# A change to a kernel

A Trainium2 kernel in Tile for eight cores. Each change is traced through the code before it is run; then its result is given, and at the end why.

## The reference

~~~python
import numpy as np
import jax
import jax.numpy as jnp
def _softmax(x, axis=-1):
    return jax.nn.softmax(x, axis=axis)
def _gelu(x):
    return jax.nn.gelu(x, approximate=True)
def _silu(x):
    return jax.nn.silu(x)
def _sigmoid(x):
    return jax.nn.sigmoid(x)
def _layernorm(x, axis=-1, eps=1e-05):
    m = jnp.mean(x, axis=axis, keepdims=True)
    v = jnp.var(x, axis=axis, keepdims=True)
    return (x - m) / jnp.sqrt(v + eps)
def _scatter_add(tgt, idx, src, axis=0):
    return tgt.at[idx].add(src)
def _segment_sum(src, seg, n):
    return jax.ops.segment_sum(src, seg, n)
kernel_name = 'mk_seq_preln_d1_jaxref_r4_9e9750'
def setup_float32(seed: int=0):
    np.random.seed(seed)
    _w = jnp.asarray
    def _L0_attn_setup():
        import jax, jax.numpy as jnp
        import numpy as np
        EPS = 1e-08
        def rms_norm_multihead(x, weight):
            x32 = x.astype(jnp.float32)
            normed = x32 * jax.lax.rsqrt(jnp.mean(x32 * x32, axis=-1, keepdims=True) + EPS)
            return normed.astype(x.dtype) * weight
        key = jax.random.key(0)
        k0, k1, k2 = jax.random.split(key, 3)
        B, L, D, H = (2, 256, 256, 16)
        d = D // H
        X = jax.random.normal(k0, (B, L, D), dtype=jnp.float32)
        Wq = jax.random.normal(k1, (D, D), dtype=jnp.float32) * 0.02
        Wv = jax.random.normal(k2, (D, D), dtype=jnp.float32) * 0.02
        q_norm_w = jnp.ones((H, d), dtype=jnp.float32)
        v_norm_w = jnp.ones((H, d), dtype=jnp.float32)
        return {'X': X, 'Wq': Wq, 'Wv': Wv, 'q_norm_w': q_norm_w, 'v_norm_w': v_norm_w}
    _L0_attn_in = _L0_attn_setup()
    def _L0_ffn_setup():
        import jax, jax.numpy as jnp
        import numpy as np
        TOP_K = 4
        CAP_FACTOR = 4
        def swiglu(x, w1, w2, w3):
            return jax.nn.silu(x @ w1) * (x @ w3) @ w2
        key = jax.random.key(0)
        ks = jax.random.split(key, 8)
        B, S, D, H, E = (2, 512, 256, 128, 32)
        Hs = 2 * H
        sd = lambda *sh: 1.0 / np.sqrt(sh[-2])
        x = jax.random.normal(ks[0], (B, S, D), dtype=jnp.float32)
        Wg = jax.random.normal(ks[1], (D, E), dtype=jnp.float32) * (1.0 / np.sqrt(D))
        W1 = jax.random.normal(ks[2], (E, D, H), dtype=jnp.float32) * (1.0 / np.sqrt(D))
        W3 = jax.random.normal(ks[3], (E, D, H), dtype=jnp.float32) * (1.0 / np.sqrt(D))
        W2 = jax.random.normal(ks[4], (E, H, D), dtype=jnp.float32) * (1.0 / np.sqrt(H))
        Ws1 = jax.random.normal(ks[5], (D, Hs), dtype=jnp.float32) * (1.0 / np.sqrt(D))
        Ws3 = jax.random.normal(ks[6], (D, Hs), dtype=jnp.float32) * (1.0 / np.sqrt(D))
        Ws2 = jax.random.normal(ks[7], (Hs, D), dtype=jnp.float32) * (1.0 / np.sqrt(Hs))
        return {'x': x, 'Wg': Wg, 'W1': W1, 'W2': W2, 'W3': W3, 'Ws1': Ws1, 'Ws2': Ws2, 'Ws3': Ws3}
    _L0_ffn_in = _L0_ffn_setup()
    _d = {'L0_attn_X': _L0_attn_in['X'], 'L0_attn_Wq': _L0_attn_in['Wq'], 'L0_attn_Wv': _L0_attn_in['Wv'], 'L0_attn_q_norm_w': _L0_attn_in['q_norm_w'], 'L0_attn_v_norm_w': _L0_attn_in['v_norm_w'], 'L0_ffn_Wg': _L0_ffn_in['Wg'], 'L0_ffn_W1': _L0_ffn_in['W1'], 'L0_ffn_W2': _L0_ffn_in['W2'], 'L0_ffn_W3': _L0_ffn_in['W3'], 'L0_ffn_Ws1': _L0_ffn_in['Ws1'], 'L0_ffn_Ws2': _L0_ffn_in['Ws2'], 'L0_ffn_Ws3': _L0_ffn_in['Ws3']}
    _x0 = _d['L0_attn_X']
    _d['L0_attn_X'] = jax.random.normal(jax.random.fold_in(jax.random.key(0), 1), (2, 2048, 256), dtype=_x0.dtype)
    del _x0
    return _d
def reference_float32(L0_attn_X, L0_attn_Wq, L0_attn_Wv, L0_attn_q_norm_w, L0_attn_v_norm_w, L0_ffn_Wg, L0_ffn_W1, L0_ffn_W2, L0_ffn_W3, L0_ffn_Ws1, L0_ffn_Ws2, L0_ffn_Ws3):
    def _L0_attn_ref(X, Wq, Wv, q_norm_w, v_norm_w):
        import jax, jax.numpy as jnp
        import numpy as np
        EPS = 1e-08
        def rms_norm_multihead(x, weight):
            x32 = x.astype(jnp.float32)
            normed = x32 * jax.lax.rsqrt(jnp.mean(x32 * x32, axis=-1, keepdims=True) + EPS)
            return normed.astype(x.dtype) * weight
        B, L, D = X.shape
        H, d = q_norm_w.shape
        K = X.reshape(B, L, H, d)
        Q = rms_norm_multihead((X @ Wq.T).reshape(B, L, H, d), q_norm_w)
        V = rms_norm_multihead((X @ Wv.T).reshape(B, L, H, d), v_norm_w)
        W = jnp.cumsum(jnp.einsum('blhd,blhe->blhde', K, V), axis=1)
        out = jnp.einsum('blhd,blhde->blhe', Q, W).reshape(B, L, D)
        return out
    def _L0_ffn_ref(x, Wg, W1, W2, W3, Ws1, Ws2, Ws3):
        import jax, jax.numpy as jnp
        import numpy as np
        TOP_K = 4
        CAP_FACTOR = 4
        def swiglu(x, w1, w2, w3):
            return jax.nn.silu(x @ w1) * (x @ w3) @ w2
        B, S, D = x.shape
        E = Wg.shape[1]
        T = B * S
        xf = x.reshape(T, D)
        scores = jax.nn.softmax(xf @ Wg, axis=-1)
        weights, indices = jax.lax.top_k(scores, TOP_K)
        P = T * TOP_K
        pair_expert = indices.reshape(-1)
        pair_token = jnp.repeat(jnp.arange(T), TOP_K)
        pair_weight = weights.reshape(-1).astype(xf.dtype)
        C = CAP_FACTOR * P // E
        y = jnp.zeros_like(xf)
        for e in range(E):
            pos = jnp.nonzero(pair_expert == e, size=C, fill_value=P)[0]
            valid = pos < P
            safe = jnp.minimum(pos, P - 1)
            tok = jnp.where(valid, pair_token[safe], 0)
            w = jnp.where(valid, pair_weight[safe], 0.0)
            xg = xf[tok]
            out = swiglu(xg, W1[e], W2[e], W3[e]) * w[:, None]
            y = y.at[tok].add(out)
        z = swiglu(xf, Ws1, Ws2, Ws3)
        return (y + z).reshape(B, S, D)
    x = L0_attn_X
    x = x + _L0_attn_ref(_layernorm(x, axis=-1), L0_attn_Wq, L0_attn_Wv, L0_attn_q_norm_w, L0_attn_v_norm_w)
    x = x + _L0_ffn_ref(_layernorm(x, axis=-1), L0_ffn_Wg, L0_ffn_W1, L0_ffn_W2, L0_ffn_W3, L0_ffn_Ws1, L0_ffn_Ws2, L0_ffn_Ws3)
    return x
_drawn_inputs = setup_float32
def setup_float32(seed=0):
    import zlib
    import numpy as np
    out = dict(_drawn_inputs(seed))
    spreads = {'L0_attn_q_norm_w': (1.0, 0.2), 'L0_attn_v_norm_w': (1.0, 0.2)}
    factors = {'L0_ffn_Wg': 8.0,
     'L0_ffn_W1': 8.0,
     'L0_ffn_W2': 8.0,
     'L0_ffn_W3': 8.0,
     'L0_ffn_Ws1': 8.0,
     'L0_ffn_Ws2': 8.0,
     'L0_ffn_Ws3': 8.0}
    for name, (base, spread) in spreads.items():
        noise = np.random.default_rng([zlib.crc32(name.encode()), seed]).standard_normal(out[name].shape)
        drawn = base * np.exp(spread * noise) if base else spread * noise
        out[name] = jnp.asarray(drawn.astype(out[name].dtype))
    for name, factor in factors.items():
        out[name] = (out[name] * factor).astype(out[name].dtype)
    return out
def setup_inputs():
    return {k: jnp.asarray(v).astype(jnp.bfloat16) for k, v in setup_float32(0).items()}
def reference(**inputs):
    out = reference_float32(**{k: v.astype(jnp.float32) for k, v in inputs.items()})
    return jax.tree.map(lambda v: v.astype(jnp.bfloat16), out)
~~~

## The kernel

This version passes the check below.

~~~python
import contextlib
import numpy as np
import ml_dtypes
import concourse.bass as bass
import concourse.tile as tile
from concourse import mybir
from concourse.libnrt import PhysicalAddress, get_dma_mask_from_physical, logical_to_physical_core_id
F32 = mybir.dt.float32
BF = mybir.dt.bfloat16
ACTF = mybir.ActivationFunctionType
ALU = mybir.AluOpType
AX = mybir.AxisListType
GROUPS = [list(range(8))]
E = 32
CAP = 2048.0
CJ = 32
def input_shard_spec():
    return {"L0_attn_X": ("core_a", ("core_b", "hbm"), None)}
def _consts():
    p = np.arange(128)
    ident = np.eye(128)
    causal = (p[:, None] <= p[None, :]).astype(np.float64)
    strict = (p[:, None] < p[None, :]).astype(np.float64)
    bd = (p[:, None] // 16 == p[None, :] // 16).astype(np.float64)
    ones = np.ones((128, 128))
    even = ((p // 16) % 2 == 0).astype(np.float64)[:, None]
    hsel = np.zeros((128, 32))
    hsel[p, p // 16] = 1.0
    hsel[p, 16 + 8 + p // 16] = 1.0
    a = np.concatenate([ident, bd, hsel, even, 1 - even], axis=1)
    b = np.concatenate([causal, strict, ones], axis=1)
    cm = np.zeros((8, 128, 16), np.float32)
    for me in range(8):
        for r in range(8):
            cm[me, :, r] = float(r < me and r // 4 == me // 4)
            cm[me, :, 8 + r] = float(r < me)
    return a.astype(ml_dtypes.bfloat16), b.astype(ml_dtypes.bfloat16), cm.reshape(8 * 128, 16)
def MASK(src, dst):
    return get_dma_mask_from_physical(src, dst)
def kernel(tc: tile.TileContext, ins: dict, outs: list) -> None:
    nc = tc.nc
    x_in = ins["L0_attn_X"]
    out_rows = outs[0][:, :, :].rearrange("b l d -> (b l) d")
    ca_np, cb_np, cm_np = _consts()
    ca_d = nc.inline_tensor(ca_np, name="ca_d")
    cb_d = nc.inline_tensor(cb_np, name="cb_d")
    cm_d = nc.inline_tensor(cm_np, name="cm_d")
    PE, ACT, DVE, POOL, SP = (mybir.EngineType.PE, mybir.EngineType.Activation, mybir.EngineType.DVE,
                              mybir.EngineType.Pool, mybir.EngineType.SP)
    with contextlib.ExitStack() as st:
        big = st.enter_context(tc.sbuf_pool(name="big", bufs=1))
        wk = st.enter_context(tc.sbuf_pool(name="wk", bufs=3))
        ps = st.enter_context(tc.psum_pool(name="ps", bufs=4))
        def pw(shape, dt=F32):
            return ps.tile(shape, dt, name="w", tag="w", bufs=4)
        def pyt(shape, dt=F32):
            return ps.tile(shape, dt, name="y", tag="y", bufs=2)
        nc.scalar.preload_act_table_set("natural_log_exp_and_others")
        x = big.tile([128, 4, 256], BF, name="x")
        xr = x_in[0, :, :].rearrange("(t p) d -> p t d", p=128)
        for h in range(2):
            nc.sync.dma_start(out=x[:, 2 * h:2 * h + 2, :], in_=xr[:, 2 * h:2 * h + 2, :])
        ca = big.tile([128, ca_np.shape[1]], BF, name="ca")
        cb = big.tile([128, cb_np.shape[1]], BF, name="cb")
        wq = big.tile([128, 2, 256], BF, name="wq")
        wv = big.tile([128, 2, 256], BF, name="wv")
        qwc = big.tile([128, 2], BF, name="qwc")
        vwb = big.tile([128, 256], BF, name="vwb")
        cm = big.tile([128, 16], F32, name="cm")
        wg = big.tile([128, 2, E], BF, name="wg")
        ws1 = big.tile([128, 2, 256], BF, name="ws1")
        ws3 = big.tile([128, 2, 256], BF, name="ws3")
        ws2 = big.tile([128, 2, 256], BF, name="ws2")
        nc.scalar.dma_start(out=ca[:], in_=ca_d[:, :])
        nc.sync.dma_start(out=wv[:], in_=ins["L0_attn_Wv"][:, :].rearrange("(c p) d -> p c d", p=128))
        nc.scalar.dma_start(out=vwb[:], in_=ins["L0_attn_v_norm_w"][:, :].flatten().partition_broadcast(128))
        nc.scalar.dma_start(out=qwc[:], in_=ins["L0_attn_q_norm_w"][:, :].flatten().rearrange("(c p) -> p c", p=128))
        nc.sync.dma_start(out=wq[:], in_=ins["L0_attn_Wq"][:, :].rearrange("(c p) d -> p c d", p=128))
        pid = nc.sync.partition_id()
        nc.sync.dma_start(out=cm[:], in_=cm_d[bass.ds(pid * 128, 128), :])
        NU = 4
        wall = big.tile([128, 3, E, 256], BF, name="wall")
        wts = [wall[:, :, 8 * u:8 * u + 8, :] for u in range(NU)]
        def load_weights(u, k):
            es = slice(8 * u, 8 * u + 8)
            if k < 2:
                nc.sync.dma_start(out=wts[u][:, k, :, :].rearrange("p e (c h) -> p e c h", c=2),
                                  in_=ins["L0_ffn_W" + "13"[k]][es, :, :].rearrange("e (p c) h -> p e c h", c=2))
            else:
                nc.sync.dma_start(out=wts[u][:, 2, :, :], in_=ins["L0_ffn_W2"][es, :, :].rearrange("e p d -> p e d"))
        wload = [(u, k) for u in range(NU) for k in range(3)]
        EARLY = 4
        for (u, k) in wload[:EARLY]:
            load_weights(u, k)
            if (u, k) == (0, 0):
                nc.sync.dma_start(out=cb[:], in_=cb_d[:, :])
        def load_rest():
            nc.sync.dma_start(out=wg[:], in_=ins["L0_ffn_Wg"][:, :].rearrange("(p c) e -> p c e", c=2))
            nc.sync.dma_start(out=ws1[:], in_=ins["L0_ffn_Ws1"][:, :].rearrange("(p c) h -> p c h", c=2))
            nc.sync.dma_start(out=ws3[:], in_=ins["L0_ffn_Ws3"][:, :].rearrange("(p c) h -> p c h", c=2))
            nc.sync.dma_start(out=ws2[:], in_=ins["L0_ffn_Ws2"][:, :].rearrange("(c p) d -> p c d", p=128))
            for (u, k) in wload[EARLY:]:
                load_weights(u, k)
        ident = ca[:, 0:128]
        bd = ca[:, 128:256]
        hsel = [ca[:, 256 + 16 * c:272 + 16 * c] for c in range(2)]
        even = ca[:, 288:289]
        odd = ca[:, 289:290]
        causal = cb[:, 0:128]
        strict = cb[:, 128:256]
        ones = cb[:, 256:384]
        st.enter_context(tc.manual_schedule(engines={PE, ACT, DVE, POOL, SP}))
        every = big.tile([128, 8, 32], BF, name="every")
        coll1 = tc.collective(replica_groups=GROUPS, shared_outs=[every[:]], sems=1)
        cc1 = coll1.__enter__()
        zer = big.tile([128, 512], BF, name="zer")
        nc.vector.memset(zer[:], 0.0)
        eps = big.tile([128, 2], F32, name="eps")
        nc.vector.memset(eps[:, 0:1], 1e-5)
        nc.vector.memset(eps[:, 1:2], 1e-8)
        pwm = pw([128, 512])
        for _ in range(9):
            nc.tensor.matmul(pwm[:], lhsT=zer[:, 0:128], rhs=zer[:], start=True, stop=True)
        iota = big.tile([128, 4, CJ, 8], BF, name="iota")
        nc.gpsimd.iota(iota[:], pattern=[[0, 4], [1, CJ], [0, 8]], base=1, channel_multiplier=0,
                       allow_small_or_imprecise_dtypes=True)
        vwq = big.tile([128, 2, 128], BF, name="vwq")
        qeo = big.tile([128, 2, 2], F32, name="qeo")
        cmI = big.tile([128, 8, 128], BF, name="cmI")
        nc.gpsimd.tensor_tensor(out=qeo[:, :, 0], in0=qwc[:], in1=even.to_broadcast([128, 2]), op=ALU.mult)
        nc.gpsimd.tensor_tensor(out=qeo[:, :, 1], in0=qwc[:], in1=odd.to_broadcast([128, 2]), op=ALU.mult)
        stats = big.tile([128, 2, 4, 6], F32, name="stats")
        mv = big.tile([128, 2, 4, 2], F32, name="mv")
        rs = big.tile([128, 2, 4], F32, name="rs")
        nb = big.tile([128, 2, 4], F32, name="nb")
        def ln_stats(i, src, t):
            nc.vector.bn_stats(out=stats[:, i, t, :], in_=src[:, t, :])
            nc.vector.bn_aggr(out=mv[:, i, t, :], in_=stats[:, i, t, :])
        def rsqrt(dst, src, e, scale=1.0):
            nc.scalar.activation(out=dst, in_=src, func=ACTF.Ln, bias=eps[:, e:e + 1], scale=scale)
            nc.scalar.activation(out=dst, in_=dst, func=ACTF.Exp, scale=-0.5)
        def ln_rstd(i, hf):
            hs = slice(2 * hf, 2 * hf + 2)
            rsqrt(rs[:, i, hs], mv[:, i, hs, 1], 0)
        def ln_apply(i, src, dst, t, eng):
            if eng == "v":
                nc.vector.tensor_scalar(out=dst[:, t, :], in0=src[:, t, :], scalar1=mv[:, i, t, 0:1],
                                        scalar2=rs[:, i, t:t + 1], op0=ALU.subtract, op1=ALU.mult)
            else:
                nc.vector.scalar_tensor_tensor(out=nb[:, i, t:t + 1], in0=mv[:, i, t, 0:1], scalar=-1.0,
                                               in1=rs[:, i, t:t + 1], op0=ALU.mult, op1=ALU.mult)
                nc.scalar.activation(out=dst[:, t, :], in_=src[:, t, :], func=ACTF.Identity,
                                     scale=rs[:, i, t:t + 1], bias=nb[:, i, t:t + 1])
        def cp(eng, out, in_):
            if eng == "v":
                return nc.vector.tensor_copy(out=out, in_=in_)
            return nc.scalar.copy(out=out, in_=in_)
        xn = big.tile([128, 4, 256], BF, name="xn")
        wvT = big.tile([128, 2, 256], BF, name="wvT")
        wvs = big.tile([128, 2, 256], BF, name="wvs")
        wqT = big.tile([128, 2, 256], BF, name="wqT")
        xnT = big.tile([128, 2, 512], BF, name="xnT")
        qT = big.tile([128, 2, 512], BF, name="qT")
        sqT = big.tile([128, 2, 512], BF, name="sqT")
        kT = [big.tile([128, 2, 512], BF, name=f"kT{i}") for i in range(2)]
        vn = big.tile([128, 4, 256], BF, name="vn")
        rv = big.tile([128, 2, 32], F32, name="rv")
        rmsq = big.tile([128, 4, 16], F32, name="rmsq")
        rq = big.tile([128, 4, 16], F32, name="rq")
        xr = big.tile([128, 4, 256], BF, name="xr")
        Lb = [None] + [big.tile([128, 2, 128], BF, name=f"Lb{t}") for t in range(1, 4)]
        Sbd = big.tile([128, 2, 128], BF, name="Sbd")
        mine = big.tile([128, 32], BF, name="mine")
        x1 = big.tile([128, 4, 256], F32, name="x1")
        xf = big.tile([128, 4, 256], BF, name="xf")
        xfT = big.tile([128, 2, 512], BF, name="xfT")
        def flip_weight(w, wT):
            pt = pw([128, 2, 256], BF)
            for c in range(2):
                for o in range(2):
                    nc.tensor.transpose(pt[:, c, o * 128:(o + 1) * 128], w[:, o, c * 128:(c + 1) * 128], ident)
            nc.scalar.copy(out=wT[:], in_=pt[:])
        def transposes(src, hf, strided):
            pt = pw([128, 2, 256], BF)
            for c in range(2):
                for tt in range(2):
                    t = 2 * hf + tt
                    sl = src[:, t, c::2] if strided else src[:, t, c * 128:(c + 1) * 128]
                    nc.tensor.transpose(pt[:, c, tt * 128:(tt + 1) * 128], sl, ident)
            return pt
        def projT(wT, hf, alloc):
            p = alloc([128, 2, 256])
            for c in range(2):
                for k in range(2):
                    nc.tensor.matmul(p[:, c, :], lhsT=wT[:, k, c * 128:(c + 1) * 128],
                                     rhs=xnT[:, k, hf * 256:(hf + 1) * 256], start=(k == 0), stop=(k == 1))
            return p
        def pot(shape, dt=F32):
            return ps.tile(shape, dt, name="o", tag="o", bufs=2)
        for t in (0, 1):
            ln_stats(0, x, t)
        ln_rstd(0, 0)
        nc.vector.bn_stats(out=stats[:, 0, 2, :], in_=x[:, 2, :])
        nc.vector.bn_stats(out=stats[:, 0, 3, :], in_=x[:, 3, :])
        ln_apply(0, x, xn, 0, "v")
        ln_apply(0, x, xn, 1, "v")
        for t in (2, 3):
            nc.vector.bn_aggr(out=mv[:, 0, t, :], in_=stats[:, 0, t, :])
        ln_rstd(0, 1)
        flip_weight(wv, wvT)
        nc.gpsimd.tensor_tensor(out=wvs[:], in0=wvT[:], in1=vwb[:].unsqueeze(1).to_broadcast([128, 2, 256]),
                                op=ALU.mult)
        pt = transposes(xn, 0, False)
        cp("v", xnT[:, :, 0:256], pt[:])
        ln_apply(0, x, xn, 2, "v")
        ln_apply(0, x, xn, 3, "v")
        pt = transposes(xn, 1, False)
        cp("v", xnT[:, :, 256:512], pt[:])
        flip_weight(wq, wqT)
        for c in range(2):
            nc.gpsimd.tensor_tensor(out=vwq[:, c, :], in0=bd, in1=qwc[:, c:c + 1].to_broadcast([128, 128]), op=ALU.mult)
        nc.gpsimd.tensor_tensor(out=cmI[:], in0=ident.unsqueeze(1).to_broadcast([128, 8, 128]),
                                in1=cm[:, 0:8].unsqueeze(2).to_broadcast([128, 8, 128]), op=ALU.mult)
        sqv, pv = [], []
        for hf in range(2):
            p = projT(wvT, hf, pw)
            sq = wk.tile([128, 2, 256], BF, name="sq")
            nc.scalar.activation(out=sq[:], in_=p[:], func=ACTF.Square)
            sqv.append(sq)
        for c in range(2):
            for i in range(2):
                nc.vector.tensor_scalar(out=kT[i][:, c, :], in0=xnT[:, c, :], scalar1=qeo[:, c, i:i + 1],
                                        scalar2=None, op0=ALU.mult)
        for hf in range(2):
            p = pw([128, 2, 256])
            for tt in range(2):
                t = 2 * hf + tt
                for c in range(2):
                    nc.tensor.matmul(p[:, tt, :], lhsT=xnT[:, c, t * 128:(t + 1) * 128], rhs=wvs[:, c, :],
                                     start=(c == 0), stop=(c == 1))
            pv.append(p)
            pss = pyt([128, 2, 16])
            for tt in range(2):
                for c in range(2):
                    nc.tensor.matmul(pss[:, tt, :], lhsT=sqv[hf][:, c, tt * 128:(tt + 1) * 128], rhs=hsel[c],
                                     start=(c == 0), stop=(c == 1), skip_group_check=True)
            rsqrt(rv[:, hf, :], pss[:].rearrange("p t h -> p (t h)"), 1, 1.0 / 16)
        pq = [projT(wqT, hf, pot) for hf in range(2)]
        for hf in range(2):
            nc.scalar.copy(out=qT[:, :, hf * 256:(hf + 1) * 256], in_=pq[hf][:])
        for hf in range(2):
            nc.vector.tensor_tensor(
                out=vn[:, 2 * hf:2 * hf + 2, :].rearrange("p t (h d) -> p (t h) d", d=16),
                in0=pv[hf][:].rearrange("p t (h d) -> p (t h) d", d=16),
                in1=rv[:, hf, :].unsqueeze(2).to_broadcast([128, 32, 16]), op=ALU.mult)
        def state(n, alloc):
            pS = alloc([128, 2, 128])
            for t in range(n):
                for c in range(2):
                    nc.tensor.matmul(pS[:, c, :], lhsT=xn[:, t, c * 128:(c + 1) * 128],
                                     rhs=vn[:, t, c * 128:(c + 1) * 128], start=(t == 0 and c == 0),
                                     stop=(t == n - 1), skip_group_check=True)
            return pS
        def square_q(i):
            sl = slice(i * 256, (i + 1) * 256)
            nc.vector.tensor_tensor(out=sqT[:, :, sl], in0=qT[:, :, sl], in1=qT[:, :, sl], op=ALU.mult)
        def query_scale_mm():
            for t in range(4):
                for c in range(2):
                    nc.tensor.matmul(psq[:, t, :], lhsT=sqT[:, c, t * 128:(t + 1) * 128], rhs=hsel[c],
                                     start=(c == 0), stop=(c == 1), skip_group_check=True)
        ats, pas = {}, {}
        KEEP_WARM = ()
        def scores(k):
            score_mm(k)
            raw_mask(k)
        def fill(n):
            pf = pw([128, 512])
            for _ in range(n):
                nc.tensor.matmul(pf[:], lhsT=zer[:, 0:128], rhs=zer[:], start=True, stop=True)
        def score_mm(k):
            tp, kk = divmod(k, 8)
            c, g = divmod(kk, 4)
            pa = pw([128, 4, 128])
            if k in KEEP_WARM:
                nc.tensor.matmul(pa[:], lhsT=zer[:, 0:128], rhs=zer[:], start=True, stop=True, skip_group_check=True)
            for j in range(4):
                t, par = tp * 2 + j // 2, j % 2
                nc.tensor.matmul(pa[:, j, :],
                                 lhsT=kT[par][g * 32:(g + 1) * 32, c, t * 128:(t + 1) * 128],
                                 rhs=qT[g * 32:(g + 1) * 32, c, t * 128:(t + 1) * 128],
                                 start=True, stop=True, skip_group_check=True)
            pas[k] = pa
        def dve_mask(k):
            at = ats[k] = wk.tile([128, 4, 128], BF, name="at", bufs=14)
            nc.vector.tensor_tensor(out=at[:], in0=pas[k][:], in1=causal.unsqueeze(1).to_broadcast([128, 4, 128]),
                                    op=ALU.mult)
        def raw_mask(k):
            at = ats[k] = wk.tile([128, 4, 128], BF, name="at", bufs=14)
            raw = wk.tile([128, 4, 128], BF, name="raw", bufs=6)
            nc.scalar.copy(out=raw[:], in_=pas[k][:])
            nc.gpsimd.affine_select(out=at[:], in_=raw[:], pattern=[[0, 4], [1, 128]], base=0,
                                    channel_multiplier=-1, compare_op=ALU.is_ge, fill=0.0)
        def intra(k):
            tp, kk = divmod(k, 8)
            c, g = divmod(kk, 4)
            for j in range(4):
                t, h = tp * 2 + j // 2, c * 8 + g * 2 + j % 2
                nc.tensor.matmul(po[t][:, h * 16:(h + 1) * 16], lhsT=ats[k][:, j, :],
                                 rhs=vn[:, t, h * 16:(h + 1) * 16], start=False, stop=False, skip_group_check=True)
        def inter(t, S):
            for c in range(2):
                nc.tensor.matmul(po[t][:, c * 128:(c + 1) * 128], lhsT=qT[:, c, t * 128:(t + 1) * 128],
                                 rhs=S[:, c, :], start=False, stop=False, skip_group_check=True)
        def local_state(n):
            pS = state(n, pyt)
            nc.vector.tensor_tensor(out=Lb[n][:], in0=pS[:], in1=vwq[:], op=ALU.mult)
        po2 = [pot([128, 2, 256]) for _ in range(2)]
        po = [po2[t // 2][:, t % 2, :] for t in range(4)]
        def clear(i, n=1):
            for _ in range(n):
                nc.tensor.matmul(po2[i][:], lhsT=zer[:, 0:128], rhs=zer[:], start=True, stop=False,
                                 skip_group_check=True)
        psq = pyt([128, 4, 16])
        square_q(0)
        scores(0)
        score_mm(1)
        dve_mask(1)
        square_q(1)
        scores(2)
        pS = state(4, pyt)
        clear(0)
        scores(3)
        score_mm(4)
        query_scale_mm()
        tot = wk.tile([128, 2, 128], F32, name="tot", bufs=1)
        nc.vector.tensor_tensor(out=tot[:], in0=pS[:], in1=vwq[:], op=ALU.mult)
        with nc.allow_low_precision(reason="one nonzero term per sum"):
            nc.vector.tensor_reduce(out=mine[:].rearrange("p (c d) -> p c d", c=2),
                                    in_=tot[:].rearrange("p c (h d) -> p c d h", d=16), axis=AX.X, op=ALU.add)
        inc = cc1.remote_dma_broadcast_einops(every[:], mine[:], remote_sem=cc1.sems[0], repeat="R p f -> S p R f")
        cc1.wait_inc(cc1.sems[0], inc, acquire=[every[:]])
        coll1.__exit__(None, None, None)
        nc.sync.dma_start(out=wts[1][0:1, 1, 0, 0:1], in_=every[0:1, 0, 0:1])
        load_rest()
        def residual(i):
            ts_ = slice(2 * i, 2 * i + 2)
            nc.vector.tensor_tensor(out=xr[:, ts_, :].rearrange("p t (h d) -> p (t h) d", d=16),
                                    in0=x[:, ts_, :].rearrange("p t (h d) -> p (t h) d", d=16),
                                    in1=rmsq[:, ts_, :].rearrange("p t h -> p (t h)").unsqueeze(2)
                                    .to_broadcast([128, 32, 16]), op=ALU.mult)
        def add_residual(i):
            nc.tensor.matmul(po2[i][:], lhsT=ident, rhs=xr[:, 2 * i:2 * i + 2, :], start=False, stop=False,
                             skip_group_check=True)
        def query_scale():
            nc.scalar.activation(out=rq[:], in_=psq[:], func=ACTF.Ln, bias=eps[:, 1:2], scale=1.0 / 16)
            nc.scalar.activation(out=rmsq[:], in_=rq[:], func=ACTF.Exp, scale=0.5)
            nc.scalar.activation(out=rq[:], in_=rq[:], func=ACTF.Exp, scale=-0.5)
        def incoming():
            psin = pyt([128, 32])
            for r in range(8):
                nc.tensor.matmul(psin[:], lhsT=cmI[:, r, :], rhs=every[:, r, :], start=(r == 0), stop=(r == 7))
            nc.vector.tensor_tensor(
                out=Sbd[:].rearrange("p c (h d) -> p c h d", d=16),
                in0=bd.rearrange("p (h d) -> p h d", d=16).unsqueeze(1).to_broadcast([128, 2, 8, 16]),
                in1=psin[:].rearrange("p (c d) -> p c d", c=2).unsqueeze(2).to_broadcast([128, 2, 8, 16]),
                op=ALU.mult)
        query_scale()
        dve_mask(4)
        clear(0)
        scores(5)
        scores(6)
        clear(1)
        residual(0)
        local_state(1)
        for k in (0, 1, 2, 3, 4):
            intra(k)
        incoming()
        score_mm(7)
        scores(8)
        dve_mask(7)
        clear(1)
        add_residual(0)
        inter(1, Lb[1])
        inter(0, Sbd)
        inter(1, Sbd)
        for k in (5, 6, 7):
            intra(k)
        scores(9)
        scores(10)
        def settle(ts_):
            for t in ts_:
                nc.vector.tensor_tensor(out=x1[:, t, :].rearrange("p (h d) -> p h d", d=16),
                                        in0=po[t].rearrange("p (h d) -> p h d", d=16),
                                        in1=rq[:, t, :].unsqueeze(2).to_broadcast([128, 16, 16]), op=ALU.mult)
        def settle_stats(ts_):
            for t in ts_:
                nc.vector.bn_stats(out=stats[:, 1, t, :], in_=x1[:, t, :])
            for t in ts_:
                nc.vector.bn_aggr(out=mv[:, 1, t, :], in_=stats[:, 1, t, :])
        wgp = big.tile([128, 2, 4, 8], BF, name="wgp")
        top = big.tile([128, 4, 8], F32, name="top")
        msk = big.tile([128, 4, E], BF, name="msk")
        rm = big.tile([128, 4, E], BF, name="rm")
        G = [big.tile([128, 4, CJ, 8], BF, name=f"G{t}") for t in range(4)]
        xg = [big.tile([128, 2, 2, 4, CJ, 8], BF, name=f"xg{h}") for h in range(2)]
        nmax = big.tile([128, 4], F32, name="nmax")
        sume = big.tile([128, 4], F32, name="sume")
        ex = big.tile([128, 4, E], F32, name="ex")
        hsh = [big.tile([128, 2, 256], BF, name=f"hsh{k}") for k in range(2)]
        plr = [None, None]
        def choose_logits(hf):
            ts_ = (2 * hf, 2 * hf + 1)
            hs = slice(2 * hf, 2 * hf + 2)
            plr[hf] = pyt([128, 2, 2, E])
            lgt, prk = plr[hf][:, 0, :, :], plr[hf][:, 1, :, :]
            for t in ts_:
                for c in range(2):
                    nc.tensor.matmul(lgt[:, t % 2, :], lhsT=xfT[:, c, t * 128:(t + 1) * 128],
                                     rhs=wgp[:, c, :, :].rearrange("p i g -> p (i g)"),
                                     start=(c == 0), stop=(c == 1), skip_group_check=True)
            for t in ts_:
                nc.vector.max(out=top[:, t, :], in_=lgt[:, t % 2, :])
            nc.vector.tensor_scalar(out=nmax[:, hs], in0=top[:, hs, 0], scalar1=-1.0, scalar2=None, op0=ALU.mult)
            nc.vector.tensor_tensor(out=msk[:, hs, :], in0=lgt, in1=top[:, hs, 3:4].to_broadcast([128, 2, E]),
                                    op=ALU.is_ge)
        def choose_rank(hf):
            hs = slice(2 * hf, 2 * hf + 2)
            prk = plr[hf][:, 1, :, :]
            nc.tensor.matmul(prk, lhsT=strict, rhs=msk[:, hs, :], start=True, stop=True, skip_group_check=True)
            nc.vector.scalar_tensor_tensor(out=rm[:, hs, :], in0=prk, scalar=1.0, in1=msk[:, hs, :],
                                           op0=ALU.add, op1=ALU.mult)
        def onehot(t, eng):
            eng.tensor_tensor(
                out=G[t][:], in0=rm[:, t, :].rearrange("p (i g) -> p i g", g=8).unsqueeze(2)
                .to_broadcast([128, 4, CJ, 8]), in1=iota[:], op=ALU.is_equal)
        def exps(hf):
            for t in (2 * hf, 2 * hf + 1):
                nc.scalar.activation(out=ex[:, t, :], in_=plr[hf][:, 0, t % 2, :], func=ACTF.Exp,
                                     bias=nmax[:, t:t + 1], accum_out=sume[:, t:t + 1])
        gps = {}
        def gather_mm(t, ns=range(4)):
            for n in ns:
                c, k = divmod(n, 2)
                gps[t, n] = pw([128, 512])
                nc.tensor.matmul(gps[t, n][:], lhsT=xf[:, t, c::2],
                                 rhs=G[t][:, 2 * k:2 * k + 2, :, :].rearrange("p i j g -> p (i j g)"),
                                 start=True, stop=True, skip_group_check=True)
        def gather_out(t, n, eng):
            c, k = divmod(n, 2)
            cp(eng, xg[t // 2][:, c, t % 2, 2 * k:2 * k + 2, :, :].rearrange("p i j g -> p (i j g)"), gps[t, n][:])
        def gather(t, engs):
            for n in range(4):
                gather_mm(t, (n,))
                gather_out(t, n, engs[n])
        def shared_in(hf):
            sl = slice(hf * 256, (hf + 1) * 256)
            pg, pu = pw([128, 2, 256]), pw([128, 2, 256])
            for (p_, w_) in ((pg, ws1), (pu, ws3)):
                for k in range(2):
                    for c in range(2):
                        nc.tensor.matmul(p_[:, k, :], lhsT=w_[:, c, k * 128:(k + 1) * 128], rhs=xfT[:, c, sl],
                                         start=(c == 0), stop=(c == 1), skip_group_check=True)
            return pg, pu
        def shared_act(hf, pg, pu):
            s = wk.tile([128, 2, 256], BF, name="s")
            nc.scalar.activation(out=s[:], in_=pg[:], func=ACTF.Silu)
            nc.vector.tensor_tensor(out=hsh[hf][:], in0=s[:], in1=pu[:], op=ALU.mult)
        def shared_out(hf):
            for t in (2 * hf, 2 * hf + 1):
                for k in range(2):
                    nc.tensor.matmul(po[t], lhsT=hsh[hf][:, k, (t % 2) * 128:(t % 2 + 1) * 128], rhs=ws2[:, k, :],
                                     start=False, stop=False, skip_group_check=True)
        nc.gpsimd.tensor_copy(out=wgp[:].rearrange("p c i g -> p c g i"),
                              in_=wg[:].rearrange("p c (g i) -> p c g i", i=4))
        settle((0, 1))
        settle_stats((0, 1))
        scores(11)
        ln_rstd(1, 0)
        residual(1)
        ln_apply(1, x1, xf, 1, "a")
        scores(12)
        local_state(2)
        ln_apply(1, x1, xf, 0, "v")
        clear(1, 4)
        add_residual(1)
        score_mm(13)
        score_mm(14)
        dve_mask(14)
        local_state(3)
        clear(0)
        pt0 = transposes(xf, 0, True)
        cp("v", xfT[:, 0, 0:256], pt0[:, 0, :])
        cp("a", xfT[:, 1, 0:256], pt0[:, 1, :])
        raw_mask(13)
        for k in (8, 9, 10):
            intra(k)
        clear(0)
        choose_logits(0)
        exps(0)
        scores(15)
        inter(2, Sbd)
        inter(3, Sbd)
        inter(2, Lb[2])
        choose_rank(0)
        onehot(0, nc.vector)
        inter(3, Lb[3])
        for k in range(11, 16):
            intra(k)
        settle((2, 3))
        settle_stats((2, 3))
        clear(0)
        gather_mm(0)
        gather_out(0, 0, "a")
        gather_out(0, 1, "a")
        gather_out(0, 2, "a")
        ln_rstd(1, 1)
        onehot(1, nc.vector)
        ln_apply(1, x1, xf, 3, "a")
        ln_apply(1, x1, xf, 2, "v")
        gather_out(0, 3, "v")
        clear(0, 2)
        gather_mm(1, (0, 1))
        gather_out(1, 0, "a")
        pt1 = transposes(xf, 1, True)
        cp("a", xfT[:, 0, 256:512], pt1[:, 0, :])
        cp("v", xfT[:, 1, 256:512], pt1[:, 1, :])
        choose_logits(1)
        gather_out(1, 1, "a")
        exps(1)
        gather_mm(1, (2, 3))
        choose_rank(1)
        gather_out(1, 2, "v")
        gather_out(1, 3, "v")
        onehot(2, nc.vector)
        onehot(3, nc.vector)
        clear(0)
        clear(1)
        cnt = big.tile([128, E], F32, name="cnt")
        cntall = big.tile([128, 8, E], F32, name="cntall")
        wf = big.tile([128, 4, E], F32, name="wf")
        wfb = big.tile([128, 4, E], BF, name="wfb")
        pc = pyt([128, 4, E])
        nc.tensor.matmul(pc[:], lhsT=ones, rhs=msk[:], start=True, stop=True, skip_group_check=True)
        cts = big.tile([128, 4, E], F32, name="cts")
        nc.vector.tensor_copy(out=cts[:], in_=pc[:])
        nc.vector.tensor_reduce(out=cnt[:], in_=cts[:].rearrange("p t e -> p e t"), axis=AX.X, op=ALU.add)
        nc.vector.reciprocal(out=sume[:], in_=sume[:])
        with tc.collective(replica_groups=GROUPS, shared_outs=[cntall[:]], sems=1) as cc:
            inc = cc.remote_dma_broadcast_einops(cntall[:], cnt[:], remote_sem=cc.sems[0], repeat="R p f -> S p R f")
            cc.wait_inc(cc.sems[0], inc, acquire=[cntall[:]])
        base = big.tile([128, 5, E], F32, name="base")
        most = big.tile([128, 2], F32, name="most")
        over = big.tile([128, 1], mybir.dt.int32, name="over")
        nc.vector.tensor_reduce(out=most[:, 0:1], in_=cts[:].rearrange("p t e -> p (t e)"), axis=AX.X, op=ALU.max)
        nc.vector.tensor_scalar(out=over[:], in0=most[:, 0:1], scalar1=float(CJ), scalar2=None, op0=ALU.is_gt)
        wo = big.tile([128, 4, E], F32, name="wo")
        so = big.tile([128, 512], BF, name="so")
        ho = big.tile([128, 512], BF, name="ho")
        def spill():
            pg, pu, py = pw([128, 512]), pw([128, 512]), pyt([128, 2, 256])
            for t in range(4):
                nc.vector.scalar_tensor_tensor(
                    out=wo[:, t, :].rearrange("p (g i) -> p i g", i=4), in0=rm[:, t, :].rearrange("p (i g) -> p i g", g=8),
                    scalar=float(CJ), in1=wfb[:, t, :].rearrange("p (i g) -> p i g", g=8), op0=ALU.is_gt, op1=ALU.mult)
            with tc.For_i(0, E) as e:
                for (p_, k) in ((pg, 0), (pu, 1)):
                    for c in range(2):
                        nc.tensor.matmul(p_[:], lhsT=wall[:, k, bass.ds(e, 1), c * 128:(c + 1) * 128],
                                         rhs=xfT[:, c, :], start=(c == 0), stop=(c == 1))
                nc.scalar.activation(out=so[:], in_=pg[:], func=ACTF.Silu)
                nc.vector.tensor_tensor(out=ho[:], in0=so[:], in1=pu[:], op=ALU.mult)
                for t in range(4):
                    nc.tensor.matmul(py[:, t % 2, :], lhsT=ho[:, t * 128:(t + 1) * 128], rhs=wall[:, 2, bass.ds(e, 1), :],
                                     start=True, stop=True, skip_group_check=True)
                    nc.vector.scalar_tensor_tensor(out=x1[:, t, :], in0=py[:, t % 2, :],
                                                   scalar=wo[:, t, bass.ds(e, 1)], in1=x1[:, t, :],
                                                   op0=ALU.mult, op1=ALU.add)
        def capacity():
            nc.gpsimd.tensor_tensor(out=ex[:], in0=ex[:], in1=msk[:], op=ALU.mult)
            nc.gpsimd.tensor_tensor(out=wf[:], in0=ex[:], in1=sume[:].unsqueeze(2).to_broadcast([128, 4, E]),
                                    op=ALU.mult)
            tmp2 = wk.tile([128, 8, E], F32, name="tmp2", bufs=1)
            nc.vector.tensor_tensor(out=tmp2[:], in0=cntall[:],
                                    in1=cm[:, 8:16].unsqueeze(2).to_broadcast([128, 8, E]), op=ALU.mult)
            nc.vector.tensor_reduce(out=base[:, 0, :], in_=tmp2[:].rearrange("p r f -> p f r"), axis=AX.X, op=ALU.add)
            for t in range(3):
                nc.gpsimd.tensor_tensor(out=base[:, t + 1, :], in0=base[:, t, :], in1=cts[:, t, :], op=ALU.add)
            nc.gpsimd.tensor_tensor(out=base[:, 0:4, :], in0=base[:, 0:4, :], in1=rm[:], op=ALU.add)
            nc.vector.scalar_tensor_tensor(out=wfb[:], in0=base[:, 0:4, :], scalar=CAP, in1=wf[:], op0=ALU.is_le,
                                           op1=ALU.mult)
        Gw = [big.tile([128, 4, CJ, 8], BF, name=f"Gw{t}") for t in range(4)]
        GwT = big.tile([128, 4, 8, 128], BF, name="GwT")
        ysb = [big.tile([128, NU, 2, 2, 256], BF, name=f"ysb{h}") for h in range(2)]
        def weigh(t):
            nc.gpsimd.tensor_tensor(
                out=Gw[t][:], in0=G[t][:], in1=wfb[:, t, :].rearrange("p (i g) -> p i g", g=8).unsqueeze(2)
                .to_broadcast([128, 4, CJ, 8]), op=ALU.mult)
        def flip(t):
            pt = pw([128, 8, 128], BF)
            gw = Gw[t][:].rearrange("p i j g -> p (i j g)")
            for g in range(8):
                nc.tensor.transpose(pt[:, g, :], gw[:, g::8], ident)
            cp("v" if t % 2 else "a", GwT[:, t, :, :], pt[:])
        def ffn_in(hf, u):
            pg, pu = pw([128, 2, 4, 64]), pw([128, 2, 4, 64])
            for (p_, k) in ((pg, 0), (pu, 1)):
                for gg in range(2):
                    for i in range(4):
                        for c in range(2):
                            nc.tensor.matmul(p_[:, gg, i, :],
                                             lhsT=wall[:, k, 8 * u + 4 * gg + i, c * 128:(c + 1) * 128],
                                             rhs=xg[hf][:, c, :, i, :, 2 * u + gg],
                                             start=(c == 0), stop=(c == 1), skip_group_check=True)
            s = wk.tile([128, 2, 4, 64], BF, name="s")
            nc.scalar.activation(out=s[:], in_=pg[:], func=ACTF.Silu)
            hh = wk.tile([128, 2, 4, 64], BF, name="hh")
            nc.vector.tensor_tensor(out=hh[:], in0=s[:], in1=pu[:], op=ALU.mult)
            return hh
        def ffn_out(hf, u, hh):
            for gg in range(2):
                py = pyt([128, 2, 256])
                for tt in range(2):
                    for i in range(4):
                        nc.tensor.matmul(py[32 * i:32 * i + 32, tt, :], lhsT=hh[:, gg, i, tt * 32:(tt + 1) * 32],
                                         rhs=wts[u][:, 2, 4 * gg + i, :], start=True, stop=True, skip_group_check=True)
                cp("v" if gg and u % 2 else "a", ysb[hf][:, u, gg, :, :], py[:])
        o = [big.tile([128, 256], BF, name=f"o{t}") for t in range(4)]
        allo = [big.tile([128, 8, 256], BF, name=f"allo{t}") for t in range(4)]
        rows = out_rows.rearrange("(r t p) d -> t p r d", t=4, p=128)
        phys = [[logical_to_physical_core_id(lg, n4, trn_type="TRN2") for lg in range(128)] for n4 in range(2)]
        n_arms = 128 if phys[0] == phys[1] else 512
        def scatter(t):
            hf, tt = t // 2, t % 2
            for u in range(NU):
                for gg in range(2):
                    nc.tensor.matmul(po[t], lhsT=GwT[:, t, 2 * u + gg, :], rhs=ysb[hf][:, u, gg, tt, :], start=False,
                                     stop=(u == NU - 1 and gg == 1), skip_group_check=True)
            nc.vector.tensor_tensor(out=o[t][:], in0=po[t], in1=x1[:, t, :], op=ALU.add)
        def ship(ts_):
            with tc.collective(replica_groups=GROUPS, shared_outs=[allo[t][:] for t in ts_], sems=len(ts_)) as cc:
                for arm in tc.SwitchCoreId([POOL, SP], n=n_arms):
                    lgc = arm.logical % 128
                    me = lgc % 8
                    ph = phys[arm.node_id_4 & 1]
                    dst = PhysicalAddress.from_phys(ph[lgc - me])
                    for k, t in enumerate(ts_):
                        cc.remote_dma(allo[t][:, me, :], o[t][:], remote_sem=cc.sems[k], pid=dst.pnc,
                                      routing_id=dst.rid, dma_engine_mask=MASK(ph[lgc], ph[lgc - me]))
                    if me == 0:
                        for k, t in enumerate(ts_):
                            n = sum(bin(MASK(ph[lgc + r], ph[lgc])).count("1") for r in range(8))
                            cc.wait_inc(cc.sems[k], n, acquire=[allo[t][:]])
                            nc.sync.dma_start(out=rows[t], in_=allo[t][:])
        hh = ffn_in(0, 0)
        sh = shared_in(0)
        shared_act(0, *sh)
        h2 = ffn_in(0, 1)
        ffn_out(0, 0, hh)
        hh = h2
        gather(2, "avav")
        shared_out(0)
        sh = shared_in(1)
        shared_act(1, *sh)
        capacity()
        flag = nc.values_load(over[0:1, 0:1], engines=[PE, ACT, DVE, POOL, SP], min_val=0, max_val=1)
        for t in range(4):
            weigh(t)
        h2 = ffn_in(0, 2)
        ffn_out(0, 1, hh)
        hh = h2
        gather(3, "avav")
        shared_out(1)
        h2 = ffn_in(0, 3)
        ffn_out(0, 2, hh)
        hh = h2
        h2 = ffn_in(1, 0)
        ffn_out(0, NU - 1, hh)
        hh = h2
        flip(0)
        h2 = ffn_in(1, 1)
        flip(1)
        ffn_out(1, 0, hh)
        hh = h2
        with tc.If(flag > 0):
            spill()
        scatter(0)
        h2 = ffn_in(1, 2)
        scatter(1)
        ffn_out(1, 1, hh)
        hh = h2
        flip(2)
        h2 = ffn_in(1, 3)
        flip(3)
        ffn_out(1, 2, hh)
        ffn_out(1, 3, h2)
        scatter(2)
        scatter(3)
        ship((0, 1, 2, 3))
~~~

## The check

Each version is built for the chip and then run in the instruction-level simulator with its race detector on. The run must end, and the outputs must be finite and agree with the reference within bounds. A version can fail by a data race, a semaphore race, a deadlock, NaN or inf, wrong values, a read of memory that it has not written, or a refusal by the build. The simulator fills memory that was never written with NaN and refuses most reads of bytes that still belong to an earlier tile. Tile gives a tile its slot at its first write; tiles of one tag take their slots in the order in which the code first writes them, while other ready work may be reordered; a deadlock over slots is found when the kernel is built. The race detector takes semaphore waits and drains, with what follows from them, as order. Queue order serves between TensorE's matmuls and transposes, except in the row-tile case below; on another engine it does not order a compute instruction's write after an earlier compute instruction's read, whatever the distance. It also counts as data races, when nothing orders them, two engines on one PSUM bank and 32-partition quadrant, reads included; two matmuls from different row tiles of one tiling mode into one bank and quadrant; and two Pool instructions in which different Q7 cores both read or both write the same 16 partitions, the cores being counted from each operand's start partition. A wait on an engine's compute instruction covers its earlier compute instructions. Most reads of SBUF or PSUM bytes last written under another tensor's name are refused, padding included.

## Change 1, to the kernel above

~~~diff
--- before.py
+++ after.py
@@ -343,9 +343,9 @@
         coll1.__exit__(None, None, None)
         nc.sync.dma_start(out=wts[1][0:1, 1, 0, 0:1], in_=every[0:1, 0, 0:1])
         load_rest()
-        def residual(i):
+        def residual(i, eng):
             ts_ = slice(2 * i, 2 * i + 2)
-            nc.vector.tensor_tensor(out=xr[:, ts_, :].rearrange("p t (h d) -> p (t h) d", d=16),
+            eng.tensor_tensor(out=xr[:, ts_, :].rearrange("p t (h d) -> p (t h) d", d=16),
                                     in0=x[:, ts_, :].rearrange("p t (h d) -> p (t h) d", d=16),
                                     in1=rmsq[:, ts_, :].rearrange("p t h -> p (t h)").unsqueeze(2)
                                     .to_broadcast([128, 32, 16]), op=ALU.mult)
@@ -371,7 +371,7 @@
         scores(5)
         scores(6)
         clear(1)
-        residual(0)
+        residual(0, nc.vector)
         local_state(1)
         for k in (0, 1, 2, 3, 4):
             intra(k)
@@ -386,6 +386,7 @@
         inter(1, Sbd)
         for k in (5, 6, 7):
             intra(k)
+        residual(1, nc.gpsimd)
         scores(9)
         scores(10)
         def settle(ts_):
@@ -476,29 +477,28 @@
         settle((0, 1))
         settle_stats((0, 1))
         scores(11)
+        score_mm(12)
+        dve_mask(12)
+        clear(1, 2)
         ln_rstd(1, 0)
-        residual(1)
+        scores(13)
         ln_apply(1, x1, xf, 1, "a")
-        scores(12)
+        score_mm(14)
+        score_mm(15)
+        raw_mask(15)
         local_state(2)
+        add_residual(1)
         ln_apply(1, x1, xf, 0, "v")
-        clear(1, 4)
-        add_residual(1)
-        score_mm(13)
-        score_mm(14)
         dve_mask(14)
-        local_state(3)
-        clear(0)
+        clear(0, 2)
         pt0 = transposes(xf, 0, True)
         cp("v", xfT[:, 0, 0:256], pt0[:, 0, :])
         cp("a", xfT[:, 1, 0:256], pt0[:, 1, :])
-        raw_mask(13)
-        for k in (8, 9, 10):
+        local_state(3)
+        for k in (8, 9, 10, 11):
             intra(k)
-        clear(0)
         choose_logits(0)
         exps(0)
-        scores(15)
         inter(2, Sbd)
         inter(3, Sbd)
         inter(2, Lb[2])
~~~

### Trace

1. The diff, hunk by hunk.
   - `residual(i, eng)`: the multiply into `xr` goes to a chosen engine. Operands are `x` (BF), `rmsq` (F32) and `xr` (BF), all SBUF.
   - `residual(0, nc.vector)`: same engine as before.
   - `residual(1, nc.gpsimd)` is added after `intra(5..7)` and before `scores(9)`.
   - Last hunk:
     - `scores(12)` becomes `score_mm(12)` with `dve_mask(12)`.
     - `clear(1, 4)` becomes `clear(1, 2)` and moves up.
     - `scores(13)` replaces the split 13.
     - `score_mm(14)`, `score_mm(15)` and `raw_mask(15)` move up.
     - `add_residual(1)` follows `local_state(2)`.
     - `clear(0)` becomes `clear(0, 2)`, and a later `clear(0)` goes.
     - `local_state(3)` moves below the `xfT` copies.
     - `for k in (8, 9, 10)` becomes `(8, 9, 10, 11)`.
     - `scores(15)` goes.
   - Resources: tags "w" (4 PSUM slots), "y" (2), "at" (14), "raw" (6), and banks `po2[0]` and `po2[1]`.

2. Is the Pool multiply legal and fed? Its operands are `x`, `rmsq` and `xr`, none in PSUM, which the Trainium skill says GpSimd cannot reach. BF times F32 into BF on Pool already occurs in the `cmI` product. All three operands start at partition 0 and each core keeps to its own 16 partitions, so no core reads what another wrote. `rmsq` is written by `query_scale()` on ACT, earlier in the code and independent of later Pool work. `x` was loaded at the start. The only reader of `xr[:, 2:4]` is `add_residual(1)` on PE, a tile dependency for which Tile makes a semaphore. This closes.

3. Does the Pool queue stall in a cycle? Its order becomes the selects of 6 and 8 (7 is a DVE mask), residual(1), then the selects of 9, 10, 11, 13 and 15. Residual(1) waits on ACT's finished `query_scale`. Each select waits on a raw copy that ACT issues in the same order, and 6 raw slots turn over in that order. No edge leads back.

4. Can the four "w" slots lock?
   - First writes on PE run 9, 10, 11, 12, 13, 14, 15, pt0, gather.
   - Score 13 needs slot 9's raw copy, 14 needs slot 10's, and 15 needs slot 11's; ACT issues all of those before the raw copy of 13.
   - pt0 needs slot 12, freed by `dve_mask(12)`. On DVE that stands after `settle_stats((0, 1))`, which waits only on earlier PE work in `po2[0]`.
   - `gather_mm(0)` needs 13 (raw copy), 14 (`dve_mask(14)`, before the pt0 copy on DVE), 15 (raw copy) and pt0 (both copies). All precede it.
   
   No cycle.

5. Cross-engine order around the new places. On DVE: mask 12, `nb` for t=1, `Lb[2]` product, `ln_apply` 0, mask 14, `xfT` copy, `Lb[3]` product. `nb` needs ACT's `ln_rstd(1, 0)`, which needs the DVE `mv` written earlier. The `Lb[2]` product needs PE's state(2), placed before the transposes. The `Lb[3]` product needs state(3), which PE issues after the transposes; these need `xf` from `ln_apply`, itself earlier on DVE. The "y" order is local 2, local 3, `plr[0]`: two slots, each freed by a DVE product ahead of `choose_logits`. The order is acyclic.

6. Is the "at" tag sound now that 15 is masked before 14? Sixteen tiles over 14 slots: the fifteenth and sixteenth first writes are tile 15's and tile 14's. They need two of the slots of tiles 0 to 7, whose `intra` calls all stand before. PE reads each tile by its `ats[k]` entry, set before its use. Closed.

7. `po2[1]`: does a clear wipe real sums? `clear(1, 2)` issues two zero matmuls with `start=True`; `add_residual(1)` then adds with `start=False` onto set bits holding zeros. The next clear of bank 1 comes after `settle((2, 3))`. Nothing between erases the sum. On `po2[0]`, `clear(0, 2)` follows `settle((0, 1))`, and later `clear(0)` calls leave zeros until `shared_out(0)`. Dropping one of them changes no value, since each leaves zeros with the bits set.

8. `po2[1]`: which terms are added, and how often?
   - The new lines issue `intra(8)`, `intra(9)`, `intra(10)` and `intra(11)`.
   - After `inter(3, Lb[3])` the code keeps `for k in range(11, 16): intra(k)`, which no hunk touches. It gives 11, 12, 13, 14, 15.
   - The old lists were 8 to 10 and 11 to 15, each k once. The new lists hold 11 twice.

9. What does the second `intra(11)` do? `divmod(11, 8)` gives tp=1, kk=3; `divmod(3, 4)` gives c=0, g=3.
   - j=0: t=2, h=6, columns 96:112.
   - j=1: t=2, h=7, columns 112:128.
   - j=2: t=3, h=6.
   - j=3: t=3, h=7.
   
   Each matmul has `start=False`. By the Trainium skill's PSUM page, a matmul without `first_mm` adds where the has_written bit is set, and the bits are set here by `clear(1, 2)`. `ats[11]` still holds the same scores: the Python reference keeps the tile live to its last read, so Tile does not release its slot early. The second pass therefore adds the same product again.

10. Could something remove the duplicate? Between the two calls PE issues `choose_logits`, the `inter` calls and work on other banks, with no clear on `po2[1]`. `settle((2, 3))` then multiplies the sum by `rq` into `x1`. Heads 6 and 7 of t=2 and t=3 get their within-chunk attention twice on every core, which is 256 of each core's 512 tokens.

11. Is the error beyond tolerance? The within-chunk part sums up to 128 products of a 16-wide query-key score with a value, so it is comparable to or larger than the residual in those columns. `x1` then feeds the layernorm, the top-4 choice with Wg scaled by 8, and the experts. Wrong rows change their norm, routing and expert output, in half of all tokens. All values stay finite.

12. Weighing. The Pool residual, slot order, clears and moved masks each close by the lines above, and no earlier stop was found. The duplicated k=11 is certain on every schedule, ordered by PE queue and so no race. The forecast is finite but wrong output in the rows of t=2 and t=3.

Verdict before the run: it gives wrong values (chance of passing: 2 in 100).

### Result

The version gave wrong values.

~~~text
AssertionError: relative error 7.387615e-02 > 2e-2
assert 0.07387614540287793 < 0.02
~~~

## Trying a fix

Steps 8 to 10 found this fault: the relative error 7.387615e-02 against the bound 2e-2 comes from the doubled `intra(11)`. The change set out to issue k=11 early, so the later `range(11, 16)` must start at 12.

~~~diff
--- before.py
+++ after.py
@@ -506,5 +506,5 @@
         onehot(0, nc.vector)
         inter(3, Lb[3])
-        for k in range(11, 16):
+        for k in range(12, 16):
             intra(k)
         settle((2, 3))
~~~

The loops now give 8 to 11 and 12 to 15, so each of the eight products enters `po2[1]` once, after the clears and before `settle((2, 3))`. Only four matmuls go; no tile, slot or clear changes, and tile 11 is released earlier. The failing run reached the comparison, so no race or deadlock stopped it first. A second value fault hidden under the first remains the small risk. Chance of passing: 95 in 100.

The patched version passed the check.

The run confirms that issuing k=11 once, at its early place, brings the outputs within the bound; the patched version was not run on a chip. The patch cures the fault: one duplicate pass goes, no order is added, and the change keeps its moves. Taking 11 out of the early list would mend it as well, but would give up the early issue of `intra(11)`. The other moves were not tested one by one.

## Why change 1 failed

The rule that decides the case is on the Trainium skill's PSUM page: without `first_mm` a matmul adds wherever the has_written bit is set, so a repeated term is summed again. Before the change, the lists 8 to 10 and 11 to 15 held each k once. A chip would be harmed too: the addition is ordinary PSUM accumulation and raises no error.

The trace in hindsight. The forecast of wrong values was right. Steps 8 and 9 decided it, by listing the two loops and expanding k=11. Step 11's comparison of the doubled part with the residual was a guess; the run measured only the error of the whole output.

Step 3's Pool order is incomplete: the `wgp` copy stands between the selects of 10 and 11. Step 4, "waits only on earlier PE work in `po2[0]`", is false: `settle` also reads `rq`, written earlier by ACT. Step 5's "itself earlier on DVE" holds only for t=0: `ln_apply(1, x1, xf, 1, "a")` writes t=1 of `xf` on ACT, with only `nb` on DVE; the order stays acyclic. Step 9's reason, "the Python reference keeps the tile live", is a guess: Tile's release depends on all accessors, and the two reused slots were not tile 11's.

To carry over. When a change moves one index of an accumulating loop into an earlier list, list every index of both loops and check that each term is added exactly once between the clear and the read-out.
